# Spike-to-continuous projection: three-pass split weights in place of half-and-join, with the prologue, sums and routing steps rescheduled

A Trainium2 kernel in raw Bass, reviewed for correctness before it was run.

## The reference

~~~python
import numpy as np
import jax
import jax.numpy as jnp
def _softmax(x, axis=-1):
    return jax.nn.softmax(x, axis=axis)
def _gelu(x):
    return jax.nn.gelu(x, approximate=True)
def _silu(x):
    return jax.nn.silu(x)
def _sigmoid(x):
    return jax.nn.sigmoid(x)
def _layernorm(x, axis=-1, eps=1e-05):
    m = jnp.mean(x, axis=axis, keepdims=True)
    v = jnp.var(x, axis=axis, keepdims=True)
    return (x - m) / jnp.sqrt(v + eps)
def _scatter_add(tgt, idx, src, axis=0):
    return tgt.at[idx].add(src)
def _segment_sum(src, seg, n):
    return jax.ops.segment_sum(src, seg, n)
kernel_name = 'mk_prb_d1_jaxref_r2_8f5741'
def setup_inputs(seed: int=0):
    np.random.seed(seed)
    _w = jnp.asarray
    def _L0_attn_setup():
        import jax, jax.numpy as jnp
        import numpy as np
        NUM_HEADS = 32
        EPS = 1e-15
        key = jax.random.key(seed)
        k1, k2, k3, k4 = jax.random.split(key, 4)
        B, N, C = (8, 2048, 512)
        x = jax.random.normal(k1, (B, N, C), dtype=jnp.float32)
        qkv_weight = jax.random.normal(k2, (3 * C, C), dtype=jnp.float32) * C ** (-0.5)
        proj_weight = jax.random.normal(k3, (C, C), dtype=jnp.float32) * C ** (-0.5)
        proj_bias = jax.random.normal(k4, (C,), dtype=jnp.float32) * 0.01
        return {'x': x, 'qkv_weight': qkv_weight, 'proj_weight': proj_weight, 'proj_bias': proj_bias}
    _L0_attn_in = _L0_attn_setup()
    def _L0_ffn_setup():
        import jax, jax.numpy as jnp
        import numpy as np
        D_MODEL = 512
        HIDDEN = 1024
        MOE_DIM = 64
        N_EXPERTS = 8
        TOP_K = 2
        EXP_HIDDEN = HIDDEN // 2
        B, S = (4, 1024)
        key = jax.random.key(seed)
        ks = jax.random.split(key, 20)
        def w(k, shape, fan_in):
            return (jax.random.normal(k, shape, dtype=jnp.float32) / np.sqrt(fan_in)).astype(jnp.float32)
        return {'inputs_embeds': jax.random.normal(ks[0], (B, S, D_MODEL), dtype=jnp.float32), 'enc_w': w(ks[1], (D_MODEL, HIDDEN), D_MODEL), 'enc_b': jnp.zeros((HIDDEN,), jnp.float32), 's2c_w': w(ks[2], (HIDDEN, MOE_DIM), HIDDEN), 's2c_b': jnp.zeros((MOE_DIM,), jnp.float32), 'r_w1': w(ks[3], (MOE_DIM, 64), MOE_DIM), 'r_b1': jnp.zeros((64,), jnp.float32), 'r_w2': w(ks[4], (64, N_EXPERTS), 64), 'r_b2': jnp.zeros((N_EXPERTS,), jnp.float32), 'e_w1': w(ks[5], (N_EXPERTS, MOE_DIM, EXP_HIDDEN), MOE_DIM), 'e_b1': jnp.zeros((N_EXPERTS, EXP_HIDDEN), jnp.float32), 'e_w2': w(ks[6], (N_EXPERTS, EXP_HIDDEN, MOE_DIM), EXP_HIDDEN), 'e_b2': jnp.zeros((N_EXPERTS, MOE_DIM), jnp.float32), 'c2s_w': w(ks[7], (MOE_DIM, HIDDEN), MOE_DIM), 'c2s_b': jnp.zeros((HIDDEN,), jnp.float32), 'dec_w': w(ks[8], (HIDDEN, D_MODEL), HIDDEN), 'dec_b': jnp.zeros((D_MODEL,), jnp.float32), 'ln_g': jnp.ones((D_MODEL,), jnp.float32), 'ln_b': jnp.zeros((D_MODEL,), jnp.float32)}
    _L0_ffn_in = _L0_ffn_setup()
    _d = {'L0_attn_x': _L0_attn_in['x'], 'L0_attn_qkv_weight': _L0_attn_in['qkv_weight'], 'L0_attn_proj_weight': _L0_attn_in['proj_weight'], 'L0_attn_proj_bias': _L0_attn_in['proj_bias'], 'L0_ffn_enc_w': _L0_ffn_in['enc_w'], 'L0_ffn_enc_b': _L0_ffn_in['enc_b'], 'L0_ffn_s2c_w': _L0_ffn_in['s2c_w'], 'L0_ffn_s2c_b': _L0_ffn_in['s2c_b'], 'L0_ffn_r_w1': _L0_ffn_in['r_w1'], 'L0_ffn_r_b1': _L0_ffn_in['r_b1'], 'L0_ffn_r_w2': _L0_ffn_in['r_w2'], 'L0_ffn_r_b2': _L0_ffn_in['r_b2'], 'L0_ffn_e_w1': _L0_ffn_in['e_w1'], 'L0_ffn_e_b1': _L0_ffn_in['e_b1'], 'L0_ffn_e_w2': _L0_ffn_in['e_w2'], 'L0_ffn_e_b2': _L0_ffn_in['e_b2'], 'L0_ffn_c2s_w': _L0_ffn_in['c2s_w'], 'L0_ffn_c2s_b': _L0_ffn_in['c2s_b'], 'L0_ffn_dec_w': _L0_ffn_in['dec_w'], 'L0_ffn_dec_b': _L0_ffn_in['dec_b'], 'L0_ffn_ln_g': _L0_ffn_in['ln_g'], 'L0_ffn_ln_b': _L0_ffn_in['ln_b']}
    _x0 = _d['L0_attn_x']
    _d['L0_attn_x'] = jax.random.normal(jax.random.fold_in(jax.random.key(seed), 1), (2, 4096, 512), dtype=_x0.dtype)
    del _x0
    return _d
def reference(L0_attn_x, L0_attn_qkv_weight, L0_attn_proj_weight, L0_attn_proj_bias, L0_ffn_enc_w, L0_ffn_enc_b, L0_ffn_s2c_w, L0_ffn_s2c_b, L0_ffn_r_w1, L0_ffn_r_b1, L0_ffn_r_w2, L0_ffn_r_b2, L0_ffn_e_w1, L0_ffn_e_b1, L0_ffn_e_w2, L0_ffn_e_b2, L0_ffn_c2s_w, L0_ffn_c2s_b, L0_ffn_dec_w, L0_ffn_dec_b, L0_ffn_ln_g, L0_ffn_ln_b):
    def _L0_attn_ref(x, qkv_weight, proj_weight, proj_bias):
        import jax, jax.numpy as jnp
        import numpy as np
        NUM_HEADS = 32
        EPS = 1e-15
        B, N, C = x.shape
        H = NUM_HEADS
        D = C // H
        qkv = jax.nn.relu(jnp.einsum('bnc,oc->bno', x, qkv_weight))
        qkv = qkv.reshape(B, N, 3, H, D)
        q, k, v = (qkv[:, :, 0], qkv[:, :, 1], qkv[:, :, 2])
        v_pad = jnp.concatenate([v, jnp.ones((B, N, H, 1), dtype=v.dtype)], axis=-1)
        vk = jnp.einsum('bnhe,bnhd->bhed', v_pad.astype(jnp.float32), k.astype(jnp.float32))
        vk_q = jnp.einsum('bhed,bnhd->bnhe', vk, q.astype(jnp.float32))
        proj_input = (vk_q[..., :D] / (vk_q[..., D:] + EPS)).astype(qkv.dtype)
        proj_input = proj_input.reshape(B, N, C)
        y = jnp.einsum('bnc,oc->bno', proj_input, proj_weight) + proj_bias
        return y
    def _L0_ffn_ref(inputs_embeds, enc_w, enc_b, s2c_w, s2c_b, r_w1, r_b1, r_w2, r_b2, e_w1, e_b1, e_w2, e_b2, c2s_w, c2s_b, dec_w, dec_b, ln_g, ln_b):
        import jax, jax.numpy as jnp
        import numpy as np
        D_MODEL = 512
        HIDDEN = 1024
        MOE_DIM = 64
        N_EXPERTS = 8
        TOP_K = 2
        EXP_HIDDEN = HIDDEN // 2
        B, S = (4, 1024)
        b, s, _ = inputs_embeds.shape
        spikes = jax.nn.sigmoid(inputs_embeds @ enc_w + enc_b)
        cont = spikes.reshape(b * s, -1) @ s2c_w + s2c_b
        rh = jax.nn.relu(cont @ r_w1 + r_b1)
        probs = jax.nn.softmax(rh @ r_w2 + r_b2, axis=-1)
        topw, topi = jax.lax.top_k(probs, TOP_K)
        topw = topw / jnp.sum(topw, axis=-1, keepdims=True)
        comb = jnp.sum(jax.nn.one_hot(topi, N_EXPERTS, dtype=cont.dtype) * topw[..., None], axis=1)
        eh = jax.nn.relu(jnp.einsum('nd,edh->neh', cont, e_w1) + e_b1)
        eo = jnp.einsum('neh,ehd->ned', eh, e_w2) + e_b2
        moe_out = jnp.einsum('ned,ne->nd', eo, comb)
        rates = jax.nn.sigmoid(moe_out @ c2s_w + c2s_b)
        x = rates.reshape(b, s, -1)
        dec = jax.nn.sigmoid(x @ dec_w + dec_b)
        mu = jnp.mean(dec, axis=-1, keepdims=True)
        var = jnp.var(dec, axis=-1, keepdims=True)
        return (dec - mu) * jax.lax.rsqrt(var + 1e-05) * ln_g + ln_b
    x = L0_attn_x
    xn = _layernorm(x, axis=-1)
    x = x + _L0_attn_ref(xn, L0_attn_qkv_weight, L0_attn_proj_weight, L0_attn_proj_bias) + _L0_ffn_ref(xn, L0_ffn_enc_w, L0_ffn_enc_b, L0_ffn_s2c_w, L0_ffn_s2c_b, L0_ffn_r_w1, L0_ffn_r_b1, L0_ffn_r_w2, L0_ffn_r_b2, L0_ffn_e_w1, L0_ffn_e_b1, L0_ffn_e_w2, L0_ffn_e_b2, L0_ffn_c2s_w, L0_ffn_c2s_b, L0_ffn_dec_w, L0_ffn_dec_b, L0_ffn_ln_g, L0_ffn_ln_b)
    return x
_drawn_inputs = setup_inputs
def setup_inputs(seed=0):
    import zlib
    import numpy as np
    out = dict(_drawn_inputs(seed))
    spreads = {'L0_ffn_enc_b': (0.0, 0.519),
     'L0_ffn_s2c_b': (0.0, 0.1),
     'L0_ffn_r_b1': (0.0, 0.287),
     'L0_ffn_r_b2': (0.0, 0.1),
     'L0_ffn_e_b1': (0.0, 0.481),
     'L0_ffn_e_b2': (0.0, 0.346),
     'L0_ffn_c2s_b': (0.0, 0.332),
     'L0_ffn_dec_b': (0.0, 0.1),
     'L0_ffn_ln_g': (1.0, 0.2),
     'L0_ffn_ln_b': (0.0, 0.1)}
    factors = {'L0_attn_qkv_weight': 3.705, 'L0_attn_proj_bias': 8.0}
    for name, (base, spread) in spreads.items():
        noise = np.random.default_rng([zlib.crc32(name.encode()), seed]).standard_normal(out[name].shape)
        drawn = base * np.exp(spread * noise) if base else spread * noise
        out[name] = jnp.asarray(drawn.astype(out[name].dtype))
    for name, factor in factors.items():
        out[name] = (out[name] * factor).astype(out[name].dtype)
    return out
~~~

## The kernel before

This version passed the check below.

Parts that the change does not touch are left out, as marked.

~~~python
from contextlib import ExitStack
import concourse.bass as bass
from concourse import mybir
ALU = mybir.AluOpType
ACT = mybir.ActivationFunctionType
AX = mybir.AxisListType
F32 = mybir.dt.float32
F32R = mybir.dt.float32r
P = 128
BATCH, SEQ, DIM = 2, 4096, 512
TOK = BATCH * SEQ
BLK = 512
NB = TOK // BLK
NT = BLK // P
KC = DIM // P
HID = 1024
HC = HID // P
MOE = 64
NE = 8
EH = 512
EC = EH // P
NJ = NE * EC
HEADS, HD = 32, 16
HG = P // HD
LN_EPS = 1e-5
DEN_EPS = 1e-15
DEC_ORDER = (2, 0, 1, 3)
COLUMNS = (("enc_b", HC), ("c2s_b", HC), ("e_b1", NJ), ("r_b1", 1), ("s2c_b", 1), ("r_b2", NE))
COLS = sum(n for _, n in COLUMNS)
SMALL = P + NE + P
# ... lines 31 to 36 left out
class Bench:
    def __init__(self, nc, ctx, tag):
        self.nc, self.ctx, self.tag = nc, ctx, tag
    def sb(self, name, shape, dt=F32):
        return self.ctx.enter_context(self.nc.sbuf_tensor(self.tag + name, shape, dt))
    def first_use(self, name, shape):
        with self.nc.sbuf_tensor(self.tag + name, shape, F32) as t:
            return t
    def psum(self, name):
        return self.ctx.enter_context(self.nc.psum_tensor(self.tag + name, [P, 512], F32))
    def sem(self, name):
        return self.ctx.enter_context(self.nc.semaphore(self.tag + name))
def pass3(pe, out, w_hi, w_lo, x_hi, x_lo, start, stop):
    pe.matmul(out, w_hi, x_hi, start=start, stop=False)
    pe.matmul(out, w_lo, x_hi, start=False, stop=False)
# ... lines 52 to 91 left out
def ffn_weights(b, branch):
    w = {}
    w["e1_raw"] = b.first_use("e1_raw", [P, NE * EH])
    w["e1"] = b.sb("e1", [P, NE * EH], F32R)
    w["enc_h"] = b.sb("enc_h", [P, KC, HID], F32R)
    w["enc_raw"] = b.first_use("enc_raw", [P, KC, HID])
    w["enc_l"] = b.sb("enc_l", [P, KC, HID], F32R)
    w["dec_h"] = b.sb("dec_h", [P, HC, DIM], F32R)
    w["dec_raw"] = b.first_use("dec_raw", [P, HC, DIM])
    w["dec_l"] = b.sb("dec_l", [P, HC, DIM], F32R)
    w["s2c_raw"] = b.sb("s2c_raw", [P, HC, MOE])
    w["s2c"] = b.sb("s2c", [P, HC, P], F32R)
    w["e2"] = b.sb("e2", [P, NJ, P], F32R)
    w["c2s_raw"] = b.first_use("c2s_raw", [P, HID])
    w["c2s"] = b.sb("c2s", [P, HID], F32R)
    w["r1"] = b.sb("r1", [P, P], F32R)
    w["r2"] = b.sb("r2", [P, NE], F32R)
    w["b2h"], w["b2l"] = b.sb("b2h", [2 * NE, P], F32R), b.sb("b2l", [2 * NE, P], F32R)
    w["twice"] = b.sb("twice", [P, P], F32R)
    w["pick"] = b.sb("pick", [2 * NE, NE], F32R)
    w["ident"] = b.sb("ident", [P, P], F32)
# ... lines 113 to 131 left out
def ffn_constants(nc, d, w):
    with ExitStack() as ctx:
# ... lines 134 to 169 left out
        def _(dve):
# ... lines 171 to 183 left out
            dve.tensor_copy(w["pick_bias"][:, :], pbf[:, :]).then_inc(const_copied, 1)
            dve.tensor_copy(w["ones"][:, :], onesf[:, :]).then_inc(const_copied, 1)
            dve.wait_ge(small_in, 16)
            dve.tensor_copy(w["r1"][:, :], r_w1).then_inc(const_copied, 1)
# ... lines 188 to 193 left out
                              ALU.subtract).then_inc(const_copied, 1)
            dve.tensor_tensor(w["b2l"][:, :], e_b2, f32(w["b2h"][:, :]), ALU.subtract).then_inc(const_copied, 1)
            dve.wait_ge(cols_in, 16)
            dve.tensor_scalar(w["enc_b"], w["enc_b"], 0.5, None, ALU.mult).then_inc(const_copied, 1)
            dve.tensor_scalar(w["c2s_b"], w["c2s_b"], 0.5, None, ALU.mult).then_inc(const_copied, 1)
            dve.wait_ge(drawn, 6)
            dve.tensor_copy(w["twice"][:, :], twicef[:, :]).then_inc(const_copied, 1)
            dve.tensor_copy(w["pick"][:, :], pickf[:, :]).then_inc(const_copied, 1)
            dve.wait_ge(const_copied, 12)
AHEAD = ("enc_part", "enc", "s2c", "part", "join", "cont")
TWO_AHEAD = ("load_x", "ln_stats", "ln_norm", "turn", "xt", "xsplit")
BEHIND = ("dec_end", "fin_stats", "fin_norm")
LAG = 4
def ffn_steps():
    at = {}
    def put(j, *steps):
        at.setdefault(j, []).extend(steps)
    for q in range(4):
        put(q, ("route", q))
    put(1, ("dec_end", 1))
    put(5, ("dec_end", 3))
    for e, (j_spread, j_z) in enumerate(((8, 9), (10, 11), (12, 13), (14, 15), (17, 19), (21, 23), (25, 27), (29, 31))):
        put(j_spread, ("spread", e))
        put(j_z, ("z", e))
    for t in range(NT):
        put(10 + t, ("fin_stats", t))
        put(15 + t, ("fin_norm", t))
        put(19 + t, ("ln_stats", t))
# ... lines 222 to 233 left out
        steps.append(("e2", j))
        if j + LAG < NJ:
            steps.append(("e1", j + LAG))
        steps += at.get(j, [])
    parts = HC * KC
    steps += [("enc_part", parts - 3), ("acc", 0), ("enc_part", parts - 2), ("s2c", HC - 2), ("turn", 0), ("xt", 0),
              ("turn", 1), ("dup", 0), ("enc_part", parts - 1), ("xt", 1), ("turn", 2), ("xsplit", 0), ("c2s", 0),
              ("enc", HC - 1), ("dec_bias", 0), ("dec_bias", 1), ("dec_bias", 3), ("turn", 3), ("c2s", 1), ("xt", 2),
              ("dec_bias", 2), ("xsplit", 1)]
    behind_dec = {0: [("s2c", HC - 1), ("xt", 3), ("xsplit", 2)], 1: [("part", 0), ("xsplit", 3)], 3: [("join", 0)],
                  4: [("cont", 0)]}
    for k in range(HC):
        steps.append(("dec", k))
        if k + 2 < HC:
            steps.append(("c2s", k + 2))
        steps += behind_dec.get(k, [])
    for name, number in (("enc_part", parts), ("enc", HC), ("s2c", HC), ("e1", NJ), ("dec_end", NT)):
        assert [k for n, k in steps if n == name] == (list(DEC_ORDER) if name == "dec_end" else list(range(number)))
    return steps
SPLITS = ([("enc", c) for c in range(KC)] + [("s2c", 0)] + [("e1", q) for q in range(4)] + [("e2", q) for q in range(2)]
          + [("c2s", 0)] + [("dec", q) for q in range(4)])
def ffn_prologue_steps():
    def norm(i):
        return [("ln_stats", t, i) for t in range(NT)] + [("ln_norm", t, i) for t in range(NT)]
    def turns(i, *between):
        steps = []
        for c in range(KC):
            steps += [("turn", c, i), ("xt", c, i)] + [(*b, i) for b in between[c:c + 1]] + [("xsplit", c, i)]
        return steps
    def splits(*names):
        return [("split_w", n, -1) for n, (name, _) in enumerate(SPLITS) if name in names]
    enc, s2c, e1, e2, c2s, dec = (splits(name) for name in ("enc", "s2c", "e1", "e2", "c2s", "dec"))
    stats, normed = norm(-1)[:NT], norm(-1)[NT:]
    steps = norm(-2) + turns(-2, *[s[:2] for s in enc]) + [("load_x", 0, -1), ("load_rest", 0, -1)]
    behind = [s2c + e1[0:1], e1[1:2] + [("s2c_sum", 0, -1)], e1[2:4], stats + e2[0:1], normed + e2[1:2], c2s + dec[0:1],
              dec[1:3], dec[3:4]]
    for m in range(HC):
        steps += [("enc_part", m * KC + c, -1) for c in range(KC)] + [("enc", m, -1)]
        if m >= 2:
            steps.append(("s2c", m - 2, -1))
        steps += behind[m]
    return steps + [("s2c", HC - 2, -1)] + turns(-1) + [("s2c", HC - 1, -1), ("part", 0, -1), ("join", 0, -1), ("cont", 0, -1),
                                                ("dec_sum", 0, -1)]
def run_ffn(nc, d, w, branch, ahead):
    with ExitStack() as ctx:
        b = Bench(nc, ctx, "f_")
        x = w["x"]
        xt = b.sb("xt", [P, 2, BLK])
        xh, xl = b.sb("xh", [P, KC, BLK], F32R), b.sb("xl", [P, KC, BLK], F32R)
        sp_t, sph, spl = b.sb("sp_t", [P, 2, BLK]), b.sb("sph", [P, 2, BLK], F32R), b.sb("spl", [P, 2, BLK], F32R)
        hid, hidh = b.sb("hid", [P, 2, BLK]), b.sb("hidh", [P, 4, BLK], F32R)
        e2_raw = b.first_use("e2_raw", [P, NJ, MOE])
# ... lines 286 to 289 left out
        z, acc = b.sb("z", [P, 2, BLK]), b.sb("acc", [P, BLK])
        out = branch.out
        st, mv = b.sb("st", [P, NT, 6]), b.sb("mv", [P, NT, 2])
        ve, rs = b.sb("ve", [P, NT]), b.sb("rs", [P, NT])
        lg, lgm, ex = b.sb("lg", [P, NT, NE]), b.sb("lgm", [P, NT, NE]), b.sb("ex", [P, NT, NE])
        top, left = b.sb("top", [P, NT, NE]), b.sb("left", [P, NT, 2 * NE])
        picked, comb = b.sb("picked", [P, NT, NE]), b.sb("comb", [P, NT, NE])
        comb_r = b.sb("comb_r", [P, NT, NE], F32R)
        s4 = b.sb("s4", [P, 5, NT])
        sumh, suml = b.sb("sumh", [P, 2], F32R), b.sb("suml", [P, 2], F32R)
        eps, eps4 = b.sb("eps", [P, NT]), branch.eps4
        bE, bD = [b.psum(f"E{i}") for i in range(2)], [b.psum(f"D{i}") for i in range(4)]
        bS, bG = b.psum("S"), b.psum("G")
        bX = [bD[0], bD[1], bG]
        sem = b.sem
        x_in, out_stored, dec_out = w["x_in"], branch.stored, branch.dec_out
        w_in = {("enc", c): w["enc_in"][c] for c in range(KC)}
        w_in[("s2c", 0)] = w["s2c_in"]
        for name, q in SPLITS:
            if (name, q) not in w_in:
                w_in[(name, q)] = sem(f"{name}_in{q}")
        dec_b_in, wh_out, wl_out, summed, biased, sumh_out, suml_out = (sem(n) for n in (
            "dec_b_in", "wh_out", "wl_out", "summed", "biased", "sumh_out", "suml_out"))
        part_out, parth_out, partl_out, join_done = (sem(n) for n in (
            "part_out", "parth_out", "partl_out", "join_done"))
        xt_stored = [sem("xt_stored0"), sem("xt_stored1")]
        turned, enc_done, s2c_done, rt1_done, logits_done = (sem(n) for n in (
            "turned", "enc_done", "s2c_done", "rt1_done", "logits_done"))
        combt_done, spread_done, e1_done, e2_done, dup_done, c2s_done, dec_done = (sem(n) for n in (
            "combt_done", "spread_done", "e1_done", "e2_done", "dup_done", "c2s_done", "dec_done"))
        xt_out, sp_out, rate_out, cont_out, rh_out, exp_out = (sem(n) for n in (
            "xt_out", "sp_out", "rate_out", "cont_out", "rh_out", "exp_out"))
        combrow_out, combb_out, hid_out, hidh_act, moeh_out = (sem(n) for n in (
            "combrow_out", "combb_out", "hid_out", "hidh_act", "moeh_out"))
# ... lines 324 to 327 left out
        rhh_out, rhl_out, route, z_out, acch_out, accl_out, moel_out = (sem(n) for n in (
            "rhh_out", "rhl_out", "route", "z_out", "acch_out", "accl_out", "moel_out"))
        last_out = sem("last_out")
        xeps = sem("xeps")
        xve, xrs, acc_out = sem("xve"), sem("xrs"), sem("acc_out")
        def split_of(name, q):
            if name == "enc":
                return w["enc_raw"][:, q, :], w["enc_h"][:, q, :], w["enc_l"][:, q, :]
            if name == "s2c":
                return w["s2c_raw"][:, :, :], w["s2c"][:, :, 0:MOE], w["s2c"][:, :, MOE:P]
            if name == "e2":
                s = slice(q * NJ // 2, (q + 1) * NJ // 2)
                return e2_raw[:, s, :], w["e2"][:, s, 0:MOE], w["e2"][:, s, MOE:P]
            if name == "dec":
                s = slice(2 * q, 2 * q + 2)
                return w["dec_raw"][:, s, :], w["dec_h"][:, s, :], w["dec_l"][:, s, :]
            s = slice(q * 1024, (q + 1) * 1024)
            return w[name + "_raw"][:, s], w[name][:, s]
        def rounded(n):
# ... lines 347 to 389 left out
        DEC = HC - 1 + NT
        @block.sync
        def _(sp):
# ... lines 393 to 396 left out
            def store_xt(blk, c):
                sp.wait_ge(xt_out, blk * KC + c + 1)
                sp.dma_start(d["xt"][:, bass.ds(blk * KC * BLK + c * BLK, BLK)],
                             xt[:, c % 2, :]).then_inc(xt_stored[c % 2], 16)
            def step(name, k, i, e):
                if name == "load_x":
                    sp.wait_ge(turned, (i + 2) * KC)
                    load_x(sp, d, w, i + 2)
                if name == "load_rest":
                    for q in range(2):
                        load("e2", q, columns("e_w2", q, 1024).rearrange("p (j n) -> p j n", n=MOE))
                    load("c2s", 0, d["c2s_w"][:, :])
                    sp.dma_start(comb_b[:, 0, :], d["dec_b"][:, :]).then_inc(dec_b_in, 16)
                    for q in range(4):
                        load("dec", q, columns("dec_w", q, 1024).rearrange("p (c n) -> p c n", n=DIM))
# ... lines 412 to 415 left out
                if name == "e1" and k == NJ - 1 and isinstance(i, int) and i == NB - 1:
                    sp.wait_ge(enc_done, NB * HC)
                    for h in range(2):
                        sp.wait_ge(xt_stored[h], 16 * NB * KC // 2)
                    sp.dma_start(ahead["xt"][:, 0:KC * BLK], d["xt"][:, 0:KC * BLK]).then_inc(ahead["xt_in"][0], 16)
                    sp.wait_ge(e1_done, NB * NJ)
                    for h in range(2):
                        sp.dma_start(ahead["wkv"][h], d["wkv"][h]).then_inc(ahead["wkv_in"][h], 16)
# ... lines 424 to 431 left out
        def _(pe):
            def take_e(e):
                bank, had = e
                if had is not None:
# ... lines 436 to 438 left out
                    else:
                        pe.wait_ge(hid_out, i * NJ + k + 1)
                return bE[bank]
            def step(name, k, i, e):
# ... lines 443 to 449 left out
                elif name == "enc_part":
                    blk = i + 1
                    m, c = divmod(k, KC)
                    if m == 0:
                        pe.wait_ge(xl_out, blk * KC + c + 1)
                        if first(i):
                            pe.wait_ge(wl_out, c + 1)
                    bank = enc_bank(m, i)
                    if c == 0:
                        wait(pe, sp_out, blk * HC + m - (1 if first(i) else 0))
                        if m == 0:
                            wait(pe, dec_out, (i - 1) * NT + 1)
                    s = slice(m * P, (m + 1) * P)
                    mm = pass3(pe, bank[:, :], w["enc_h"][:, c, s], w["enc_l"][:, c, s], xh[:, c, :], xl[:, c, :],
                               c == 0, c == KC - 1)
                    if c == KC - 1:
                        mm.then_inc(enc_done, 1)
                elif name == "s2c_sum":
                    pe.wait_ge(wl_out, SPLITS.index(("s2c", 0)) + 1)
                    for c in range(HC):
                        m = pe.matmul(bG[:, 0:2], w["s2c"][:, c, :], w["ones"][:, 0:2], start=(c == 0),
                                      stop=(c == HC - 1))
                    m.then_inc(summed, 1)
                    pe.wait_ge(suml_out, 1)
                    pe.matmul(bG[:, 2:4], w["twice"][:, :], sumh[:, :], start=True, stop=False)
                    pe.matmul(bG[:, 2:4], w["twice"][:, :], suml[:, :], start=False, stop=True).then_inc(summed, 1)
                elif name == "dec_sum":
                    pe.wait_ge(wl_out, len(SPLITS))
                    pe.wait_ge(cont_out, 1)
                    for c in range(HC):
                        pe.matmul(bS[:, :], w["ones"][:, 0:1].broadcast_to([P, P]), w["dec_h"][:, c, :], start=(c == 0), stop=False)
                        m = pe.matmul(bS[:, :], w["ones"][:, 0:1].broadcast_to([P, P]), w["dec_l"][:, c, :], start=False,
                                      stop=(c == HC - 1))
                    m.then_inc(summed, 1)
                elif name == "join":
                    pe.wait_ge(partl_out, i + 2)
                    pe.matmul(bS[:, :], w["twice"][:, :], conth[:, :], start=True, stop=False)
                    pe.matmul(bS[:, :], w["twice"][:, :], contl[:, :], start=False, stop=True).then_inc(join_done, 1)
                elif name == "s2c":
                    blk = i + 1
                    if k == 0 and isinstance(i, int) and i == 0:
                        pe.wait_ge(biased, 2)
                    pe.wait_ge(spl_out, blk * HC + k + 1)
                    if k == 0:
                        wait(pe, cont_out, blk)
                    pe.matmul(bS[:, :], w["s2c"][:, k, :], sph[:, k % 2, :], start=(k == 0), stop=False)
                    pe.matmul(bS[:, :], w["s2c"][:, k, :], spl[:, k % 2, :], start=False, stop=(k == HC - 1))\
                        .then_inc(s2c_done, 1)
                elif name == "rt1":
                    pe.wait_ge(contl_out, i + 1)
                    wait(pe, rate_out, i * HC)
                    pe.matmul(bG[:, :], w["r1"][:, :], conth[:, :], start=True, stop=False)
                    pe.matmul(bG[:, :], w["r1"][:, :], contl[:, :], start=False, stop=True).then_inc(rt1_done, 1)
                elif name == "logits":
                    pe.wait_ge(rhl_out, i + 1)
                    for t in range(NT):
                        s = slice(t * P, (t + 1) * P)
# ... lines 507 to 509 left out
                elif name == "comb_t":
                    pe.wait_ge(route, i * 16 + 16)
                    for t in range(NT):
                        m = pe.transpose(bG[:, t * P:(t + 1) * P], w["comb_pad"][:, t, :], w["ident"][:, :])
                    m.then_inc(combt_done, 1)
                elif name == "spread":
# ... lines 516 to 520 left out
                    pe.matmul(bD[3][:, :], w["pick"][:, k:k + 1].broadcast_to([2 * NE, P]), w["rows"][0:2 * NE, :],
                              start=True, stop=True).then_inc(spread_done, 1)
                elif name == "e1":
                    bank = take_e(e)
                    s = slice(k * P, (k + 1) * P)
                    pe.matmul(bank[:, :], w["e1"][:, s], conth[:, :], start=True, stop=False)
                    pe.matmul(bank[:, :], w["e1"][:, s], contl[:, :], start=False, stop=True).then_inc(e1_done, 1)
                elif name == "e2":
                    expert, q = divmod(k, EC)
                    pe.wait_ge(hidl_out, i * NJ + k + 1)
                    if q == 0 and expert < 2:
                        wait(pe, dec_out, (i - 1) * NT + expert + 2)
# ... lines 533 to 547 left out
                elif name == "c2s":
# ... lines 549 to 552 left out
                    pe.matmul(bG[:, :], w["c2s"][:, s], midh[:, :], start=True, stop=False)
                    pe.matmul(bG[:, :], w["c2s"][:, s], midl[:, :], start=False, stop=True).then_inc(c2s_done, 1)
                elif name == "dec_bias":
                    if k == 0:
                        if isinstance(i, int) and i == 0:
                            pe.wait_ge(biased, 4)
                        pe.wait_ge(z_out, i * NE + NE)
                    elif k == 2 and not (isinstance(i, int) and i == NB - 1):
# ... lines 561 to 578 left out
        def _(act):
            def step(name, k, i, e):
                if name == "split_w":
                    act.wait_ge(w_in[SPLITS[k]], 16)
                    raw, hi, *lo = split_of(*SPLITS[k])
                    if lo:
                        act.activation(hi, raw, ACT.Copy).then_inc(wh_out, 1)
                    else:
                        wait(act, wl_out, k - 1)
                        act.activation(rounded(k), raw[MOE:P, :], ACT.Copy)
                        act.activation(hi[0:MOE, :], raw[0:MOE, :], ACT.Copy).then_inc(wh_out, 1)
                elif name == "dec_sum":
                    act.wait_ge(wl_out, len(SPLITS))
                elif name == "xt":
                    blk = i + 2
                    n = blk * KC + k
                    act.wait_ge(turned, n + 1)
                    if not (isinstance(n, int) and n < 2):
                        act.wait_ge(xl_out, n - 1)
                        act.wait_ge(xt_stored[k % 2], (blk * KC // 2 + k // 2) * 16)
                    act.activation(xt[:, k % 2, :], bE[e[0]][:, :], ACT.Copy).then_inc(xt_out, 1)
                elif name == "enc":
                    n = (i + 1) * HC + k
                    act.wait_ge(enc_done, n + 1)
                    wait(act, spl_out, n - 1)
                    act.activation(sp_t[:, k % 2, :], enc_bank(k, i)[:, :], ACT.Tanh,
                                   bias=w["enc_b"][:, k:k + 1], scale=0.5).then_inc(sp_out, 1)
                    act.wait_ge(sp_out, n + 1)
                    wait(act, s2c_done, n - 1)
                    act.activation(sph[:, k % 2, :], sp_t[:, k % 2, :], ACT.Copy).then_inc(sph_out, 1)
                elif name == "part":
                    blk = i + 1
                    act.wait_ge(s2c_done, blk * HC + HC)
                    wait(act, rhl_out, blk)
                    act.activation(cont[:, :], bS[:, :], ACT.Copy).then_inc(part_out, 1)
                elif name == "cont":
                    blk = i + 1
                    act.wait_ge(join_done, blk + 1)
                    if first(i):
                        act.wait_ge(biased, 1)
                    act.activation(cont[:, :], bS[:, :], ACT.Identity, bias=w["s2c_b"], scale=0.5)\
                        .then_inc(cont_out, 1)
                elif name == "rt1":
                    act.wait_ge(rt1_done, i + 1)
                    act.wait_ge(contl_out, i + 1)
                    act.activation(cont[:, :], bG[:, :], ACT.Relu, bias=w["r_b1"]).then_inc(rh_out, 1)
                elif name == "route" and k == 0:
                    act.wait_ge(route, i * 16 + 3)
                    act.activation(ex[:, :, :], lgm[:, :, :], ACT.Exp).then_inc(exp_out, 1)
                elif name == "comb_t":
                    act.wait_ge(combt_done, i + 1)
                    if isinstance(i, int) and i == 0:
                        act.wait_ge(biased, 4)
                    wait(act, dup_done, i)
                    act.activation(w["rows"][0:2 * NE, :], bG[0:2 * NE, :], ACT.Copy).then_inc(combrow_out, 1)
                elif name == "spread":
                    n = i * NE + k
                    act.wait_ge(spread_done, n + 1)
                    wait(act, z_out, n - 1)
                    act.activation(comb_b[:, k % 2, :], bD[3][:, :], ACT.Copy).then_inc(combb_out, 1)
                elif name == "e1":
                    n = i * NJ + k
                    act.wait_ge(e1_done, n + 1)
                    if k >= 2:
                        act.wait_ge(hidl_out, n - 1)
# ... lines 644 to 647 left out
                    if k % 2:
# ... lines 649 to 651 left out
                        else:
                            wait(act, dec_done, i * DEC)
                        act.activation(hidh[:, k % 4, :], hid[:, k % 2, :], ACT.Copy).then_inc(hidh_act, 1)
                elif name == "dup":
                    act.wait_ge(dup_done, i + 1)
                    act.activation(midh[:, :], bG[:, :], ACT.Copy).then_inc(moeh_out, 1)
                elif name == "c2s":
                    n = i * HC + k
# ... lines 660 to 662 left out
                    else:
                        act.wait_ge(hidl_out, i * NJ + NJ - 1 + k)
                        if k % 2:
                            act.wait_ge(hidh_act, i * (NJ // 2) + NJ // 2)
                    act.activation(hid[:, k % 2, :], bG[:, :], ACT.Tanh, bias=w["c2s_b"][:, k:k + 1], scale=0.5)\
                        .then_inc(rate_out, 1)
# ... lines 669 to 677 left out
        def _(dve):
            def hold(k, sem, value):
                branch.hold(dve, k, sem, value)
            def split(src, hi, lo, hi_sem, lo_sem, n):
                dve.tensor_copy(hi, src).then_inc(hi_sem, 1)
                dve.wait_ge(hi_sem, n)
                dve.tensor_tensor(lo, src, f32(hi), ALU.subtract).then_inc(lo_sem, 1)
            def step(name, k, i, e):
                if name == "split_w":
                    dve.wait_ge(wh_out, k + 1)
                    raw, hi, *lo = split_of(*SPLITS[k])
                    if lo:
                        dve.tensor_tensor(lo[0], raw, f32(hi), ALU.subtract).then_inc(wl_out, 1)
                    else:
                        dve.tensor_tensor(hi[MOE:P, :], raw[MOE:P, :], f32(rounded(k)), ALU.subtract)\
                            .then_inc(wl_out, 1)
                elif name == "s2c_sum":
                    dve.wait_ge(summed, 1)
                    split(bG[:, 0:2], sumh[:, :], suml[:, :], sumh_out, suml_out, 1)
                    dve.wait_ge(summed, 2)
                    dve.scalar_tensor_tensor(out=w["s2c_b"], in0=bG[:, 2:3], scalar=0.5, in1=w["s2c_b"],
                                             op0=ALU.mult, op1=ALU.add).then_inc(biased, 1)
                elif name == "dec_sum":
                    dve.wait_ge(summed, 3)
                    dve.wait_ge(dec_b_in, 16)
                    dve.scalar_tensor_tensor(out=z[:, 0, :], in0=comb_b[:, 0, :], scalar=2.0, in1=bS[:, :],
                                             op0=ALU.mult, op1=ALU.add).then_inc(biased, 1)
                    dve.wait_ge(biased, 2)
                    dve.tensor_copy(w["rows"][64:P, :], z[64:P, 0, :]).then_inc(biased, 1)
                    dve.wait_ge(biased, 3)
                    dve.tensor_tensor(w["rows"][96:P, :], z[96:P, 0, :], f32(w["rows"][96:P, :]),
                                      ALU.subtract).then_inc(biased, 1)
                elif name == "ln_stats":
                    blk = i + 2
# ... lines 712 to 726 left out
                    dve.wait_ge(xt_out, n + 1)
                    wait(dve, enc_done, (i + 2) * HC)
                    split(xt[:, k % 2, :], xh[:, k, :], xl[:, k, :], xh_out, xl_out, n + 1)
                elif name == "enc":
                    n = (i + 1) * HC + k
                    dve.wait_ge(sph_out, n + 1)
                    wait(dve, s2c_done, n - 1)
                    dve.tensor_tensor(spl[:, k % 2, :], sp_t[:, k % 2, :], f32(sph[:, k % 2, :]), ALU.subtract)\
                        .then_inc(spl_out, 1)
                elif name == "part":
                    blk = i + 1
                    dve.wait_ge(part_out, blk + 1)
                    wait(dve, e1_done, blk * NJ)
                    split(cont[:, :], conth[:, :], contl[:, :], parth_out, partl_out, blk + 1)
                elif name == "cont":
                    blk = i + 1
                    dve.wait_ge(cont_out, blk + 1)
                    split(cont[:, :], conth[:, :], contl[:, :], conth_out, contl_out, blk + 1)
                elif name == "rt1":
                    dve.wait_ge(rh_out, i + 1)
                    wait(dve, c2s_done, i * HC)
                    split(cont[:, :], midh[:, :], midl[:, :], rhh_out, rhl_out, i + 1)
                elif name == "route":
                    r = i * 16
                    wide = [P, NT, NE]
                    def over(q):
                        return s4[:, q, :].unsqueeze(2).broadcast_to(wide)
                    def after(n, ins):
                        ins.then_inc(route, 1)
                        dve.wait_ge(route, r + n)
                    if k == 0:
                        dve.wait_ge(logits_done, i + 1)
                        after(1, dve.tensor_tensor(lg[:, :, :], bG[:, 0:NT * NE].rearrange("p (t e) -> p t e", e=NE),
                                                   w["r_b2"].unsqueeze(1).broadcast_to(wide), ALU.add))
                        after(2, dve.tensor_reduce(s4[:, 0, :], lg[:, :, :], AX.X, ALU.max))
                        dve.tensor_tensor(lgm[:, :, :], lg[:, :, :], over(0), ALU.subtract).then_inc(route, 1)
                    elif k == 1:
                        dve.wait_ge(exp_out, i + 1)
                        after(4, dve.tensor_reduce(s4[:, 1, :], ex[:, :, :], AX.X, ALU.add))
                        after(5, dve.reciprocal(s4[:, 2, :], s4[:, 1, :]))
                        dve.tensor_tensor(w["probs"][:, :, 0:NE], ex[:, :, :], over(2), ALU.mult).then_inc(route, 1)
                    elif k == 2:
                        hold(2, route, r + 6)
                        for t in range(NT):
                            m = dve.max(top[:, t, :], w["probs"][:, t, 0:NE])
                        after(7, m)
                        dve.tensor_copy(w["top2"][:, :, 0:2], top[:, :, 0:2]).then_inc(route, 1)
                        hold(3, route, r + 8)
                        for t in range(NT):
                            m = dve.match_replace(left[:, t, :], w["top2"][:, t, :], w["probs"][:, t, :], -2.0)
                        m.then_inc(route, 1)
                    elif k == 3:
                        dve.wait_ge(route, r + 9)
                        after(10, dve.scalar_tensor_tensor(
                            out=picked[:, :, :], in0=left[:, :, 0:NE], scalar=0.0,
# ... lines 782 to 786 left out
                        wait(dve, combt_done, i)
                        dve.tensor_copy(w["comb_pad"][:, :, 0:NE], f32(comb_r[:, :, :])).then_inc(route, 1)
                        dve.tensor_tensor(w["comb_pad"][:, :, NE:2 * NE], comb[:, :, :], f32(comb_r[:, :, :]),
                                          ALU.subtract).then_inc(route, 1)
                elif name == "e1":
                    n = i * NJ + k
# ... lines 793 to 796 left out
                    if k % 2:
                        dve.wait_ge(hidh_act, i * (NJ // 2) + k // 2 + 1)
                    else:
                        dve.wait_ge(hid_out, n + 1)
                        dve.tensor_copy(hidh[:, k % 4, :], hid[:, k % 2, :]).then_inc(hidh_dve, 1)
                        dve.wait_ge(hidh_dve, i * (NJ // 2) + k // 2 + 1)
                    dve.tensor_tensor(hidl[:, k % 4, :], hid[:, k % 2, :], f32(hidh[:, k % 4, :]), ALU.subtract)\
                        .then_inc(hidl_out, 1)
                elif name == "z":
                    e = k
                    dve.wait_ge(e2_done, i * NJ + e * EC + EC)
                    dve.wait_ge(combb_out, i * NE + e + 1)
                    if e == 0:
# ... lines 810 to 822 left out
                elif name == "dup":
                    dve.wait_ge(moeh_out, i + 1)
                    dve.tensor_tensor(midl[:, :], bG[:, :], f32(midh[:, :]), ALU.subtract).then_inc(moel_out, 1)
                elif name == "c2s":
                    n = i * HC + k
# ... lines 828 to 830 left out
                    else:
                        dve.wait_ge(e2_done, i * NJ + NJ)
                    split(hid[:, k % 2, :], hidh[:, k % 4, :], hidl[:, k % 4, :], rateh_out, ratel_out, n + 1)
                elif name == "fin_stats":
# ... lines 835 to 861 left out
VW = 2 * P + 2
# ... lines 863 to 885 left out
def run_keyvalue(nc, d, kv, att, branch, ahead):
    with ExitStack() as ctx:
# ... lines 888 to 909 left out
        PAIRS = NB // 2
        PER_SEQ = PAIRS // BATCH
        TP = 2 * NT
# ... lines 913 to 1078 left out
def run_attention(nc, d, kv, att, out_dram):
    with ExitStack() as ctx:
# ... lines 1081 to 1269 left out
        def _(dve):
            def split_x(i, c):
                dve.wait_ge(xh_out, i * KC + c + 1)
                dve.tensor_tensor(xl[:, c, :], xt[:, c, :], f32(xh[:, c, :]), ALU.subtract).then_inc(xl_out, 1)
            def out_tile(i, t):
                j = i - 1
# ... lines 1276 to 1279 left out
            def reciprocals(i, half):
                o = slice(half * BLK // 2, (half + 1) * BLK // 2)
                dve.reciprocal(rc[:, o], dsum[:, o]).then_inc(rc_out, 1)
            def body(i, s, ahead=True, attend=True, more=True):
                for m in range(KC):
                    if attend:
# ... lines 1286 to 1337 left out
def build(nc, d, out_dram):
    d = dict(d)
    d["xt"] = nc.dram_tensor("xt_scratch", [P, NB * KC * BLK], F32).ap()
    d["ffn"] = nc.dram_tensor("ffn_scratch", [TOK // P, P, DIM], F32).ap()
# ... lines 1342 to 1364 left out
def kernel(**inputs):
# ... lines 1366 to 1368 left out
    a = {k.removeprefix("L0_ffn_").removeprefix("L0_attn_"): np.asarray(v) for k, v in inputs.items()}
    def chunked(m):
        c = m.shape[0] // P
        return m.reshape(c, P, -1).transpose(1, 0, 2).reshape(P, -1)
    def every(v):
        return np.broadcast_to(v.reshape(1, -1), (P, v.size))
    def twice(m):
        return np.concatenate([m, m], axis=0)
    qkv_t = a["qkv_weight"].T
    vectors = {
        "enc_b": a["enc_b"].reshape(HC, P).T,
        "c2s_b": a["c2s_b"].reshape(HC, P).T,
        "e_b1": a["e_b1"].reshape(NJ, P).T,
        "r_b1": twice(a["r_b1"].reshape(MOE, 1)),
        "s2c_b": twice(a["s2c_b"].reshape(MOE, 1)),
        "r_b2": every(a["r_b2"]),
    }
    host = {
        "x": a["x"].reshape(TOK // P, P, DIM),
        "enc_w": chunked(a["enc_w"]),
        "s2c_w": chunked(a["s2c_w"]),
        "e_w1": twice(a["e_w1"].transpose(1, 0, 2).reshape(MOE, NE * EH)),
        "e_w2": chunked(a["e_w2"].reshape(NE * EH, MOE)),
        "c2s_w": twice(a["c2s_w"]),
        "dec_w": chunked(a["dec_w"]),
        "small": np.concatenate([twice(np.concatenate([a["r_w1"], a["r_w1"]], axis=1)), twice(a["r_w2"]),
                                 np.tile(np.concatenate([a["e_b2"], a["e_b2"]], axis=1), (P // NE, 1))], axis=1),
        "cols": np.concatenate([vectors[name] for name, _ in COLUMNS], axis=1),
        "ln_g": every(a["ln_g"]),
        "dec_b": every(a["dec_b"]),
# ... lines 1399 to 1404 left out
    for name, v in host.items():
        v = np.ascontiguousarray(v)
        arrays[f"in_{name}"] = v
        d[name] = nc.dram_tensor(f"in_{name}", v.shape, mybir.dt.from_np(v.dtype), kind="ExternalInput").ap()
    out = nc.dram_tensor("out_y", (TOK // P, P, DIM), F32, kind="ExternalOutput").ap()
# ... lines 1410 to 1413 left out
~~~

## The change

The projection from the 1024 tanh units to the 64 MoE inputs used to keep high and low weight halves side by side. It then needed an evacuation, a split and a `twice` matmul to add the halves. The new version stores the weight with its 64 columns duplicated, split into `s2c_h` and `s2c_l`, and accumulates three products with `pass3`, so `bS` holds the finished sum in both halves. The `part` and `join` steps and their semaphores disappear, `cont` reads `bS` directly and earlier, and the column sum for the bias needs one PE group. The prologue splits and the four routing steps are spaced to suit the shorter chain.

~~~diff
--- before.py
+++ after.py
@@ -98,10 +98,11 @@
     w["enc_l"] = b.sb("enc_l", [P, KC, HID], F32R)
     w["dec_h"] = b.sb("dec_h", [P, HC, DIM], F32R)
     w["dec_raw"] = b.first_use("dec_raw", [P, HC, DIM])
     w["dec_l"] = b.sb("dec_l", [P, HC, DIM], F32R)
-    w["s2c_raw"] = b.sb("s2c_raw", [P, HC, MOE])
-    w["s2c"] = b.sb("s2c", [P, HC, P], F32R)
+    w["s2c_h"] = b.sb("s2c_h", [P, HC, P], F32R)
+    w["s2c_raw"] = b.first_use("s2c_raw", [P, HC, P])
+    w["s2c_l"] = b.sb("s2c_l", [P, HC, P], F32R)
     w["e2"] = b.sb("e2", [P, NJ, P], F32R)
     w["c2s_raw"] = b.first_use("c2s_raw", [P, HID])
     w["c2s"] = b.sb("c2s", [P, HID], F32R)
     w["r1"] = b.sb("r1", [P, P], F32R)
@@ -199,18 +200,18 @@
             dve.wait_ge(drawn, 6)
             dve.tensor_copy(w["twice"][:, :], twicef[:, :]).then_inc(const_copied, 1)
             dve.tensor_copy(w["pick"][:, :], pickf[:, :]).then_inc(const_copied, 1)
             dve.wait_ge(const_copied, 12)
-AHEAD = ("enc_part", "enc", "s2c", "part", "join", "cont")
+AHEAD = ("enc_part", "enc", "s2c", "cont")
 TWO_AHEAD = ("load_x", "ln_stats", "ln_norm", "turn", "xt", "xsplit")
 BEHIND = ("dec_end", "fin_stats", "fin_norm")
 LAG = 4
 def ffn_steps():
     at = {}
     def put(j, *steps):
         at.setdefault(j, []).extend(steps)
-    for q in range(4):
-        put(q, ("route", q))
+    for q, j in enumerate((0, 2, 3, 4)):
+        put(j, ("route", q))
     put(1, ("dec_end", 1))
     put(5, ("dec_end", 3))
     for e, (j_spread, j_z) in enumerate(((8, 9), (10, 11), (12, 13), (14, 15), (17, 19), (21, 23), (25, 27), (29, 31))):
         put(j_spread, ("spread", e))
@@ -239,10 +240,9 @@
     steps += [("enc_part", parts - 3), ("acc", 0), ("enc_part", parts - 2), ("s2c", HC - 2), ("turn", 0), ("xt", 0),
               ("turn", 1), ("dup", 0), ("enc_part", parts - 1), ("xt", 1), ("turn", 2), ("xsplit", 0), ("c2s", 0),
               ("enc", HC - 1), ("dec_bias", 0), ("dec_bias", 1), ("dec_bias", 3), ("turn", 3), ("c2s", 1), ("xt", 2),
               ("dec_bias", 2), ("xsplit", 1)]
-    behind_dec = {0: [("s2c", HC - 1), ("xt", 3), ("xsplit", 2)], 1: [("part", 0), ("xsplit", 3)], 3: [("join", 0)],
-                  4: [("cont", 0)]}
+    behind_dec = {0: [("s2c", HC - 1), ("xt", 3), ("xsplit", 2)], 1: [("xsplit", 3)], 2: [("cont", 0)]}
     for k in range(HC):
         steps.append(("dec", k))
         if k + 2 < HC:
             steps.append(("c2s", k + 2))
@@ -264,17 +264,15 @@
         return [("split_w", n, -1) for n, (name, _) in enumerate(SPLITS) if name in names]
     enc, s2c, e1, e2, c2s, dec = (splits(name) for name in ("enc", "s2c", "e1", "e2", "c2s", "dec"))
     stats, normed = norm(-1)[:NT], norm(-1)[NT:]
     steps = norm(-2) + turns(-2, *[s[:2] for s in enc]) + [("load_x", 0, -1), ("load_rest", 0, -1)]
-    behind = [s2c + e1[0:1], e1[1:2] + [("s2c_sum", 0, -1)], e1[2:4], stats + e2[0:1], normed + e2[1:2], c2s + dec[0:1],
+    behind = [s2c + e1[0:1], e1[1:3], e1[3:4] + [("s2c_sum", 0, -1)], stats + e2[0:1], normed + e2[1:2], c2s + dec[0:1],
               dec[1:3], dec[3:4]]
     for m in range(HC):
-        steps += [("enc_part", m * KC + c, -1) for c in range(KC)] + [("enc", m, -1)]
+        steps += [("enc_part", m * KC + c, -1) for c in range(KC)] + [("enc", m, -1)] + behind[m]
         if m >= 2:
             steps.append(("s2c", m - 2, -1))
-        steps += behind[m]
-    return steps + [("s2c", HC - 2, -1)] + turns(-1) + [("s2c", HC - 1, -1), ("part", 0, -1), ("join", 0, -1), ("cont", 0, -1),
-                                                ("dec_sum", 0, -1)]
+    return steps + [("s2c", HC - 2, -1)] + turns(-1) + [("s2c", HC - 1, -1), ("cont", 0, -1), ("dec_sum", 0, -1)]
 def run_ffn(nc, d, w, branch, ahead):
     with ExitStack() as ctx:
         b = Bench(nc, ctx, "f_")
         x = w["x"]
@@ -295,9 +293,8 @@
         top, left = b.sb("top", [P, NT, NE]), b.sb("left", [P, NT, 2 * NE])
         picked, comb = b.sb("picked", [P, NT, NE]), b.sb("comb", [P, NT, NE])
         comb_r = b.sb("comb_r", [P, NT, NE], F32R)
         s4 = b.sb("s4", [P, 5, NT])
-        sumh, suml = b.sb("sumh", [P, 2], F32R), b.sb("suml", [P, 2], F32R)
         eps, eps4 = b.sb("eps", [P, NT]), branch.eps4
         bE, bD = [b.psum(f"E{i}") for i in range(2)], [b.psum(f"D{i}") for i in range(4)]
         bS, bG = b.psum("S"), b.psum("G")
         bX = [bD[0], bD[1], bG]
@@ -307,12 +304,10 @@
         w_in[("s2c", 0)] = w["s2c_in"]
         for name, q in SPLITS:
             if (name, q) not in w_in:
                 w_in[(name, q)] = sem(f"{name}_in{q}")
-        dec_b_in, wh_out, wl_out, summed, biased, sumh_out, suml_out = (sem(n) for n in (
-            "dec_b_in", "wh_out", "wl_out", "summed", "biased", "sumh_out", "suml_out"))
-        part_out, parth_out, partl_out, join_done = (sem(n) for n in (
-            "part_out", "parth_out", "partl_out", "join_done"))
+        dec_b_in, wh_out, wl_out, summed, biased = (sem(n) for n in (
+            "dec_b_in", "wh_out", "wl_out", "summed", "biased"))
         xt_stored = [sem("xt_stored0"), sem("xt_stored1")]
         turned, enc_done, s2c_done, rt1_done, logits_done = (sem(n) for n in (
             "turned", "enc_done", "s2c_done", "rt1_done", "logits_done"))
         combt_done, spread_done, e1_done, e2_done, dup_done, c2s_done, dec_done = (sem(n) for n in (
@@ -333,9 +328,9 @@
         def split_of(name, q):
             if name == "enc":
                 return w["enc_raw"][:, q, :], w["enc_h"][:, q, :], w["enc_l"][:, q, :]
             if name == "s2c":
-                return w["s2c_raw"][:, :, :], w["s2c"][:, :, 0:MOE], w["s2c"][:, :, MOE:P]
+                return w["s2c_raw"][:, :, :], w["s2c_h"][:, :, :], w["s2c_l"][:, :, :]
             if name == "e2":
                 s = slice(q * NJ // 2, (q + 1) * NJ // 2)
                 return e2_raw[:, s, :], w["e2"][:, s, 0:MOE], w["e2"][:, s, MOE:P]
             if name == "dec":
@@ -466,36 +461,29 @@
                         mm.then_inc(enc_done, 1)
                 elif name == "s2c_sum":
                     pe.wait_ge(wl_out, SPLITS.index(("s2c", 0)) + 1)
                     for c in range(HC):
-                        m = pe.matmul(bG[:, 0:2], w["s2c"][:, c, :], w["ones"][:, 0:2], start=(c == 0),
+                        pe.matmul(bG[:, 0:2], w["s2c_h"][:, c, :], w["ones"][:, 0:2], start=(c == 0), stop=False)
+                        m = pe.matmul(bG[:, 0:2], w["s2c_l"][:, c, :], w["ones"][:, 0:2], start=False,
                                       stop=(c == HC - 1))
                     m.then_inc(summed, 1)
-                    pe.wait_ge(suml_out, 1)
-                    pe.matmul(bG[:, 2:4], w["twice"][:, :], sumh[:, :], start=True, stop=False)
-                    pe.matmul(bG[:, 2:4], w["twice"][:, :], suml[:, :], start=False, stop=True).then_inc(summed, 1)
                 elif name == "dec_sum":
                     pe.wait_ge(wl_out, len(SPLITS))
                     pe.wait_ge(cont_out, 1)
                     for c in range(HC):
                         pe.matmul(bS[:, :], w["ones"][:, 0:1].broadcast_to([P, P]), w["dec_h"][:, c, :], start=(c == 0), stop=False)
                         m = pe.matmul(bS[:, :], w["ones"][:, 0:1].broadcast_to([P, P]), w["dec_l"][:, c, :], start=False,
                                       stop=(c == HC - 1))
                     m.then_inc(summed, 1)
-                elif name == "join":
-                    pe.wait_ge(partl_out, i + 2)
-                    pe.matmul(bS[:, :], w["twice"][:, :], conth[:, :], start=True, stop=False)
-                    pe.matmul(bS[:, :], w["twice"][:, :], contl[:, :], start=False, stop=True).then_inc(join_done, 1)
                 elif name == "s2c":
                     blk = i + 1
                     if k == 0 and isinstance(i, int) and i == 0:
                         pe.wait_ge(biased, 2)
                     pe.wait_ge(spl_out, blk * HC + k + 1)
                     if k == 0:
                         wait(pe, cont_out, blk)
-                    pe.matmul(bS[:, :], w["s2c"][:, k, :], sph[:, k % 2, :], start=(k == 0), stop=False)
-                    pe.matmul(bS[:, :], w["s2c"][:, k, :], spl[:, k % 2, :], start=False, stop=(k == HC - 1))\
-                        .then_inc(s2c_done, 1)
+                    pass3(pe, bS[:, :], w["s2c_h"][:, k, :], w["s2c_l"][:, k, :], sph[:, k % 2, :], spl[:, k % 2, :],
+                          k == 0, k == HC - 1).then_inc(s2c_done, 1)
                 elif name == "rt1":
                     pe.wait_ge(contl_out, i + 1)
                     wait(pe, rate_out, i * HC)
                     pe.matmul(bG[:, :], w["r1"][:, :], conth[:, :], start=True, stop=False)
@@ -605,18 +593,14 @@
                                    bias=w["enc_b"][:, k:k + 1], scale=0.5).then_inc(sp_out, 1)
                     act.wait_ge(sp_out, n + 1)
                     wait(act, s2c_done, n - 1)
                     act.activation(sph[:, k % 2, :], sp_t[:, k % 2, :], ACT.Copy).then_inc(sph_out, 1)
-                elif name == "part":
+                elif name == "cont":
                     blk = i + 1
                     act.wait_ge(s2c_done, blk * HC + HC)
-                    wait(act, rhl_out, blk)
-                    act.activation(cont[:, :], bS[:, :], ACT.Copy).then_inc(part_out, 1)
-                elif name == "cont":
-                    blk = i + 1
-                    act.wait_ge(join_done, blk + 1)
                     if first(i):
                         act.wait_ge(biased, 1)
+                    wait(act, rhl_out, blk)
                     act.activation(cont[:, :], bS[:, :], ACT.Identity, bias=w["s2c_b"], scale=0.5)\
                         .then_inc(cont_out, 1)
                 elif name == "rt1":
                     act.wait_ge(rt1_done, i + 1)
@@ -692,14 +676,12 @@
                         dve.tensor_tensor(hi[MOE:P, :], raw[MOE:P, :], f32(rounded(k)), ALU.subtract)\
                             .then_inc(wl_out, 1)
                 elif name == "s2c_sum":
                     dve.wait_ge(summed, 1)
-                    split(bG[:, 0:2], sumh[:, :], suml[:, :], sumh_out, suml_out, 1)
-                    dve.wait_ge(summed, 2)
-                    dve.scalar_tensor_tensor(out=w["s2c_b"], in0=bG[:, 2:3], scalar=0.5, in1=w["s2c_b"],
+                    dve.scalar_tensor_tensor(out=w["s2c_b"], in0=bG[:, 0:1], scalar=0.5, in1=w["s2c_b"],
                                              op0=ALU.mult, op1=ALU.add).then_inc(biased, 1)
                 elif name == "dec_sum":
-                    dve.wait_ge(summed, 3)
+                    dve.wait_ge(summed, 2)
                     dve.wait_ge(dec_b_in, 16)
                     dve.scalar_tensor_tensor(out=z[:, 0, :], in0=comb_b[:, 0, :], scalar=2.0, in1=bS[:, :],
                                              op0=ALU.mult, op1=ALU.add).then_inc(biased, 1)
                     dve.wait_ge(biased, 2)
@@ -732,16 +714,12 @@
                     dve.wait_ge(sph_out, n + 1)
                     wait(dve, s2c_done, n - 1)
                     dve.tensor_tensor(spl[:, k % 2, :], sp_t[:, k % 2, :], f32(sph[:, k % 2, :]), ALU.subtract)\
                         .then_inc(spl_out, 1)
-                elif name == "part":
-                    blk = i + 1
-                    dve.wait_ge(part_out, blk + 1)
-                    wait(dve, e1_done, blk * NJ)
-                    split(cont[:, :], conth[:, :], contl[:, :], parth_out, partl_out, blk + 1)
                 elif name == "cont":
                     blk = i + 1
                     dve.wait_ge(cont_out, blk + 1)
+                    wait(dve, e1_done, blk * NJ)
                     split(cont[:, :], conth[:, :], contl[:, :], conth_out, contl_out, blk + 1)
                 elif name == "rt1":
                     dve.wait_ge(rh_out, i + 1)
                     wait(dve, c2s_done, i * HC)
@@ -1385,9 +1363,9 @@
     }
     host = {
         "x": a["x"].reshape(TOK // P, P, DIM),
         "enc_w": chunked(a["enc_w"]),
-        "s2c_w": chunked(a["s2c_w"]),
+        "s2c_w": np.concatenate([chunked(a["s2c_w"]).reshape(P, HC, MOE)] * 2, axis=2).reshape(P, HC * P),
         "e_w1": twice(a["e_w1"].transpose(1, 0, 2).reshape(MOE, NE * EH)),
         "e_w2": chunked(a["e_w2"].reshape(NE * EH, MOE)),
         "c2s_w": twice(a["c2s_w"]),
         "dec_w": chunked(a["dec_w"]),
~~~

## The check

The check is the build for the chip, then a run in the instruction-level simulator with its race detector on. The run must end, and the outputs must be finite and agree with the reference within bounds. The ways it can end:

A. it passes
B. a data race: two accesses to the same memory (SBUF, PSUM or DRAM) that nothing orders, a PSUM bank conflict among them
C. a semaphore race: a wait that different increments can meet, or an increment or clear that is not ordered with a wait and can change what the wait sees
D. deadlock or hang: instructions wait on each other for ever, whether the build finds the cycle, the simulator stops, or the run times out
E. NaN or inf turns up in an output or on the way
F. wrong values: finite, but they differ from the reference by more than the check allows
G. a read of memory that was never written or still holds another tile's data, or an access out of bounds
H. the build refuses the kernel: no space, an operand or instruction that the hardware rules do not allow, or a check of the builder such as low-precision accumulation
I. the chip stops the program with an error

## The review, before the run

**Layout and values.** The host array becomes `[P, HC, 128]` with the 64 columns repeated, so the output on partitions 0-63 and 64-127 is the same sum. That is what `twice` produced before. `pass3` drops only the low-times-low product, as the encoder already does. `s2c_sum` adds the high and low parts against ones, starting only at `c == 0` of the first matmul, and the bias takes `bG[:, 0:1]`. Safe.

**`s2c_raw` over `s2c_l`.** `first_use` releases the space and the next `sb` of equal size takes it, the pattern of `enc_raw`/`enc_l`. ACT copies raw to `s2c_h` and raises `wh_out`. DVE waits `wh_out >= k + 1` and subtracts in place. Safe.

**`bS`.**
- PE writes it in `s2c`; ACT reads it in `cont` after `act.wait_ge(s2c_done, blk * HC + HC)`.
- `s2c_done` rises once per k, on the last of three matmuls, so it also covers both reads of `sph`.
- The next block's first write has `wait(pe, cont_out, blk)`.
- `dec_sum` waits `cont_out >= 1`, and block 1's `s2c` waits `biased >= 2`, after DVE has read `bS`.

**`cont`, `conth`, `contl`.** The wait on `rhl_out >= blk` moved to ACT's `cont`, so the previous router split has finished reading the buffer. The wait `e1_done >= blk * NJ` moved to DVE's `cont`, before the first write of `conth`. PE's `rt1` precedes those `e1` matmuls, so its reads are covered. Both guards of the removed steps survive.

**Counts.** `summed` is now 1 from `s2c_sum` and 2 from `dec_sum`, and the DVE waits read 1 and 2. `biased` still counts 1, then 2 to 4. Split numbers stay sequential: s2c is 4, e1 is 5 to 8, so `wh_out` and `wl_out` still match.

**Prologue order.** `s2c_sum` now sits in `behind[2]`, and `behind[m]` comes before `("s2c", m - 2)`. PE therefore passes `wl_out >= 5` before its first use of `s2c_h`. ACT's `enc` for k = 2 waits `s2c_done >= 1`, while PE reaches `s2c` 0 only after `s2c_sum`. That sum needs split 4, which ACT and DVE finish in `behind[0]`, before `enc` 2. PE no longer waits on `suml_out` inside `s2c_sum`, so no cycle closes.

**`bG`.** The DVE read raises `biased`. ACT's first `cont` waits for it, then `contl_out` releases PE's `rt1`. Prologue encoder banks cannot include `bG` in an unordered way, judging by the earlier version, whose sum had no wait on `sp_out`.

**Steady state.** `cont` after `dec` 2 follows `s2c` 7 after `dec` 0; ACT and DVE in between need only `c2s` and `xt`/`xsplit`. The last trip skips it through `AHEAD`.

**Routing.** The last step moves from j = 3 to j = 4. PE's `comb_t` waits `route >= i * 16 + 16`. If it stood at j = 3, PE would block before the `e1` matmuls that DVE needs first. Its place is not shown. The first `spread` is at j = 8, and at an equal j the route entry is put first, so any place from 4 to 7 is sound.

**Least trust.** Two things rest on unseen lines.
- The load of `s2c_raw` is untouched although the tile is now `[P, 8, 128]`. A rearrange fixed at `n=MOE` would give 16 by 64, which the build may refuse; one by `HC` fits.
- SBUF grows by 2 KiB per partition (4096 + 4096 against 2048 + 4096), less the tiny `sumh`/`suml`. The Trainium skill's SBUF page gives about 208 KiB usable. The visible tiles, with guesses for the hidden ones, come near 200 KiB or more, so room is likely but unproved. `e1` and the encoder weights, which the prefetches wait on, come before s2c and do not move.

Chances: A 73%, B 4%, C 1%, D 4%, E 1%, F 4%, G 2%, H 10%, I 1%.

Forecast: A

## The result

The version passed the check.

## Why

No tool message or trial with a part left out is shown, so the passing run says that the whole holds. The reasons below come from the code.

**PE's only wait for the s2c weights.** The `s2c` step waits on `spl_out` and, at k = 0, on `cont_out` (for i = 0 also on `biased`). It never waits on `wl_out`. In the prologue, `enc_part` waits `wl_out` only up to 4, while the s2c split is number 4 and finishes at 5. What orders `s2c_h` and `s2c_l` for PE is the line in `s2c_sum`: `pe.wait_ge(wl_out, SPLITS.index(("s2c", 0)) + 1)`.

`s2c_sum` moved from `behind[1]` to `behind[2]`. Under the old order, `("s2c", 0)` at m = 2 would come before it and would read the weights with no order. Appending `behind[m]` ahead of the `s2c` step prevents that.

**No cycle at the new place.** In code order at m = 2, PE has `s2c_sum` and then `s2c` 0. DVE has `enc` 2 and then its half of `s2c_sum`. ACT's `enc` 2 waits `s2c_done >= 1` before it writes `sph`, and DVE's `enc` 2 waits `sph_out >= 3`.

Had PE kept `pe.wait_ge(suml_out, 1)` inside `s2c_sum`, PE would wait for DVE, DVE for ACT, and ACT for PE's `s2c` 0. Removing the second stage of the sum breaks that ring (the variant was not run). What PE still needs, `wl_out >= 5`, is produced in `behind[0]`.

**The guards of the removed steps.** `wait(act, rhl_out, blk)` now stands in ACT's `cont`, so the router's split of the last block has read `cont` before it is overwritten. `wait(dve, e1_done, blk * NJ)` stands in DVE's `cont`, so every `e1` matmul has read `conth` and `contl`. Dropping either line with `part` would have left the order to longer chains: `rhl_out` through `logits` and `route` for `cont`, and `e1_done` through `hidl_out` and `e2_done` for `conth` and `contl`.

**`bS`.** The last of each three matmuls raises `s2c_done`, and `cont` waits `blk * HC + HC`. The next block's first write has `wait(pe, cont_out, blk)`. `start` is set only at k = 0, so one accumulation group is open at a time.

**`bG` and the counts.** PE writes the sum once and `summed` reaches 1. DVE reads it and raises `biased` to 1, which ACT's first `cont` waits for. `contl_out` follows, and PE's `rt1` needs that. `dec_sum` raises `summed` to 2 and DVE waits for 2. A wait left at 3 would have hung.

**Weights in place.** `s2c_raw` is now 4 KiB per partition, the same as `s2c_l`, and is followed by it. Assuming that the released space is reused, as the names suggest, DVE's subtraction reads and writes matching elements after ACT has copied `s2c_h`. With `s2c_h` declared after the raw tile instead, the rounded copy would destroy the low part.

**Values.** The host repeats the 64 columns, so both halves of `bS` hold the sum that `twice` used to form, less the low-times-low product that `pass3` leaves out. `bG[:, 0:1]` is likewise already complete.

**Not settled.** The load of `s2c_raw`, the third matmul of `pass3`, the prologue's encoder banks, the place of `comb_t` and the SBUF total stand on left-out lines. The pass shows that they work, not why.

## On a chip

A simulator pass does not show how the chip rounds values written as float32r, on which the high and low weight parts depend; nothing shown measures it. The ScalarE page of the Trainium skill describes activation functions as table approximations with an error budget per function, so the tanh values that feed this projection may differ slightly from the exact function.

## The review in hindsight

The forecast was right. The deciding step was the prologue trace: PE "passes `wl_out >= 5` before its first use of `s2c_h`", followed by the check that ACT's `enc` for k = 2 can still proceed. That is where the reordering could have failed, as a race or as a hang. Tracing both moved waits, on `rhl_out` and on `e1_done`, accounted for the guards of the removed steps.

Two points were left open. The sentence "`e1` and the encoder weights, which the prefetches wait on, come before s2c and do not move" fits the lines shown, if space is given in code order: the prefetches into `ahead` wait on `enc_done` and `e1_done`, and `ffn_weights` allocates those tiles before s2c. It does not cover the tiles allocated after `s2c_h`, which change address. Whether their new addresses overlap memory that another phase uses was not settled.

The SBUF figure "near 200 KiB or more" rested on guesses for hidden tiles. The 10% on a build refusal was fair on that ground.

## What to carry to other kernels

When a step is moved in a schedule shared by several engines, ask which of its waits later steps rely on without repeating them; here `s2c` depends on the `wl_out` wait inside `s2c_sum`. When a step is deleted, list each wait it held and find the line that now holds it, then recount every semaphore it used to raise. When a step that waits on another engine moves ahead of work that engine needs, write out each engine's code order and look for a ring.
